# A change to a kernel

A Trainium2 kernel in raw Bass. Each change is traced through the code before it is run; then its result is given, and at the end why.

## The inputs

The reference program's inputs, by name, type and shape:

~~~text
x: float32 [64, 128, 256]
ctx_1024: float32 [64, 128, 256]
mask_Bx1xSxS2_ik1: int32 [64, 1, 128, 128]
L0_attn_Wq: float32 [256, 1024]
L0_attn_Wk: float32 [256, 1024]
L0_attn_Wv: float32 [256, 1024]
L0_attn_Wo: float32 [1024, 256]
L0_attn_rel_bias: float32 [32, 16]
L0_attn_h_bias: float32 [32, 16]
L0_attn_v_bias: float32 [32, 16]
L0_xattn_w_q: float32 [256, 256]
L0_xattn_w_k: float32 [256, 256]
L0_xattn_w_v: float32 [256, 256]
L0_xattn_w_o: float32 [256, 256]
L0_ffn_Ws: float32 [256, 8]
L0_ffn_bs: float32 [8]
L0_ffn_W1: float32 [8, 256, 1024]
L0_ffn_b1: float32 [8, 1024]
L0_ffn_W2: float32 [8, 1024, 256]
L0_ffn_b2: float32 [8, 256]
L1_attn_W_qkv: float32 [256, 768]
L1_attn_b_qkv: float32 [768]
L1_attn_W_proj: float32 [256, 256]
L1_attn_b_proj: float32 [256]
L1_xattn_W_out: float32 [256, 256]
L1_xattn_b_out: float32 [256]
L1_ffn_gate_w: float32 [16, 256]
L1_ffn_w_gate: float32 [16, 256, 128]
L1_ffn_w_up: float32 [16, 256, 128]
L1_ffn_w_down: float32 [16, 128, 256]
L1_ffn_sw_gate: float32 [256, 128]
L1_ffn_sw_up: float32 [256, 128]
L1_ffn_sw_down: float32 [128, 256]
~~~

## The kernel

This version passes the check below. Parts that the changes do not touch are left out, as marked.

~~~python
from contextlib import ExitStack
import concourse.bass as bass
from concourse import mybir
from concourse.alu_op_type import AluOpType as ALU
ACT = mybir.ActivationFunctionType
AX = mybir.AxisListType
F32 = mybir.dt.float32
BF16 = mybir.dt.bfloat16
I32 = mybir.dt.int32
U32 = mybir.dt.uint32
F32R = mybir.dt.float32r
P = 128
NB = 64
D = 256
DC = D // P
UNITS = NB // 2
HEADS = 16
GH = 8
EPS = 1e-5
MASKED = -1e30
BIG = 3.0e38
# ... lines 22 to 25 left out
        self.per = {}
    def done(self, kind):
        self.n[kind] = self.n.get(kind, 0) + 1
    def count(self, kind, ahead=0, scale=1):
        base = scale * (self.n.get(kind, 0) + ahead)
        if self.i is None:
            return base
        return self.i * (scale * self.per.get(kind, 0)) + base
    def half(self, kind, which):
        base = (self.n.get(kind, 0) + 1 - which) // 2
        if self.i is None:
            return base
        return self.i * (self.per.get(kind, 0) // 2) + base
    def enter(self, i, body, kinds):
        self.i = i
        self.per = {}
# ... lines 42 to 65 left out
        self.made.append(self.nc.alloc_semaphore(name=f"{self.tag}_{n}"))
# ... lines 67 to 73 left out
        self.nc, self.ctx, self.tag = nc, ctx, tag
        self.semaphores = ctx.enter_context(Semaphores(nc, tag))
    def sb(self, n, shape, dt=F32):
        return self.ctx.enter_context(self.nc.sbuf_tensor(f"{self.tag}_{n}", shape, dt))
    def pb(self, n, shape=(P, 512), dt=F32):
        return self.ctx.enter_context(self.nc.psum_tensor(f"{self.tag}_{n}", list(shape), dt))
    def sem(self, n):
        return self.semaphores(n)
def wait(eng, sem, value):
    if isinstance(value, int) and value <= 0:
        return
    eng.wait_ge(sem, value)
def token_rows(t, first, n):
    return t[bass.ds(first, n), :, :].rearrange("b p c -> p b c")
def load_split(nc, tag, parts, plain):
    with ExitStack() as ctx:
        sem = ctx.enter_context(Semaphores(nc, tag))
        full = [ctx.enter_context(nc.sbuf_tensor(f"{tag}_full{n}", list(high.shape), F32)) for n, (high, _, _) in enumerate(parts)]
# ... lines 92 to 104 left out
            def _(dve):
                for n, (high, _, sources) in enumerate(parts):
                    dve.wait_ge(loaded[n], 16 * len(sources))
                    nc.vector.tensor_copy(high.bitcast(F32R), full[n][tuple(slice(None) for _ in high.shape)]).then_inc(highs_made, 1)
            @block.gpsimd
            def _(pool):
                for n, (high, low, _) in enumerate(parts):
                    pool.wait_ge(highs_made, n + 1)
                    nc.gpsimd.tensor_tensor(low.bitcast(F32R), full[n][tuple(slice(None) for _ in high.shape)], high, ALU.subtract).then_inc(lows_made, 1)
                pool.wait_ge(lows_made, len(parts))
def split_terms(weight, data):
    return [(weight[0], data[0]), (weight[0], data[1]), (weight[1], data[0])]
def attention_phase(nc, tag, kind, x_in, x_out, ctx_in, mask_in, ident, w, bias, qmask):
    own = kind == "self"
    HD = 64 if own else 16
    CW = GH * HD // P
    OC = HEADS * HD // P
    TILE = 64 if own else 32
    PER = TILE // HD
    scale = 1.0 if own else (0.25 if kind == "project" else 1.0 / 16.0)
    order = list(range(GH)) if own else [h for e in range(PER) for h in range(e, GH, PER)]
    npt, nmisc = (2, 1) if kind == "plain" else (1, 2)
    def unit(u, prev, nxt):
        o = 1 - u
        steps = []
# ... lines 130 to 172 left out
    def drain(u):
        steps = [("N", u, 3), ("T", u, 2, 0), ("V", u, 1), ("O", u, 1), ("T", u, 2, 1), ("WO", 0, False),
                 ("T", u, 3, 0), ("V", u, 2)]
        if own:
            steps.append(("O", u, 2))
        return steps + [("T", u, 3, 1), ("V", u, 3), ("O", u, 3), ("WO", 1, False)]
    pre = {"self": [("LN1", 0), ("LN2", 0), ("LNT", 0)] + [("QK", 0, c) for c in range(8)],
           "project": [("LDC", 0), ("LN1", 0), ("LN2", 0), ("LNT", 0), ("QP", 0), ("CT", 0), ("KP", 0)],
           "plain": [("LDC", 0), ("LN1", 0), ("LN2", 0), ("LNT", 0), ("CT", 0)]}[kind] + [("UNIT", 0), ("S", 0, 0)]
    if own:
        pre.append(("VP", 0, 0))
    post = drain(1)
    MISC = ("LNT", "CT", "QK", "QP", "KP", "VP", "WO")
    def splits(k):
        return k == "LNT" and kind != "plain" or k == "CT" and kind == "project"
    def kinds(s):
        k = [s[0]]
        if s[0] in MISC:
            k.append("MISC")
        if splits(s[0]):
            k.append("SPLIT")
        k += ["LINK"] * {"LN1": 2}.get(s[0], 0)
        return k
    def ran(wk, s):
        for k in kinds(s):
            wk.done(k)
    body = unit(1, True, True) + unit(0, True, True)
    first, last = unit(0, False, True) + body, unit(1, True, False)
    turns = (UNITS - 4) // 2
    with ExitStack() as ctx:
        sem = ctx.enter_context(Semaphores(nc, tag))
        def sb(n, shape, dt=F32):
            return ctx.enter_context(nc.sbuf_tensor(f"{tag}_{n}", shape, dt))
        def pb(n):
            return ctx.enter_context(nc.psum_tensor(f"{tag}_{n}", [P, 512], F32))
        xs = [sb(f"xs{u}", [P, 2, D]) for u in range(2)]
        xres = [sb(f"xres{b}", [P, D]) for b in range(2)]
        xout = [sb(f"xout{b}", [P, D]) for b in range(2)]
        xn = sb("xn", [P, 2, D])
        xnT = [sb(f"xnT_{part}", [P, DC, 2 * P]) for part in ("high", "low")]
        stats = sb("stats", [P, 2, 6])
        mv = sb("mv", [P, 2, 2])
        var = sb("var", [P, 2])
        rstd = sb("rstd", [P, 2])
        power = sb("power", [P, 2])
# ... lines 218 to 226 left out
            maskraw = sb("maskraw", [P, 2, P], I32)
            maskadd = [sb(f"maskadd{u}", [P, 2, P]) for u in range(2)]
        if kind == "project":
            cT = [sb(f"cT_{part}", [P, DC, 2 * P]) for part in ("high", "low")]
        prob = [sb(f"prob{g}", [P, GH, P]) for g in range(4)]
        nmax = [sb(f"nmax{g}", [P, GH]) for g in range(4)]
        rsum = [sb(f"rsum{g}", [P, GH]) for g in range(4)]
        rinv = [sb(f"rinv{g}", [P, GH]) for g in range(4)]
        probT = [[sb(f"probT{g}{j}", [P, 4, P]) for j in range(2)] for g in range(2)]
        oT = [sb(f"oT_{part}", [P, OC, P]) for part in ("high", "low")]
        s_ps = [[pb(f"s{g}{j}") for j in range(2)] for g in range(2)]
        t_ps = [pb(f"t{j}") for j in range(npt)]
        m_ps = [pb(f"m{j}") for j in range(nmisc)]
        o_ps = pb("o")
        s_x = [sem(f"x_loaded{u}") for u in range(2)]
        s_c = [sem(f"ctx_loaded{u}") for u in range(2)]
        s_mk = sem("mask_loaded")
        s_xres = [sem(f"xres_loaded{b}") for b in range(2)]
        s_out = [sem(f"x_stored{b}") for b in range(2)]
        s_scores = sem("scores_made")
        s_less = sem("score_heads_biased")
        s_exp = sem("prob_heads_made")
        s_rinv = sem("row_sums_inverted")
        s_norm = sem("prob_halves_normed")
        s_pt = sem("prob_halves_transposed")
        s_ptc = sem("prob_halves_copied")
        s_pv = sem("group_outputs_made")
        s_ohigh = sem("output_highs_made")
        s_osplit = sem("outputs_split")
        s_vc = sem("values_spread")
        s_zero = sem("value_zeros_set")
        s_mfull = [sem(f"misc{j}_full") for j in range(nmisc)]
        s_mfree = [sem(f"misc{j}_free") for j in range(nmisc)]
        s_var = sem("variances_made")
        s_rstd = sem("rstd_made")
        s_ln = sem("norms_made")
        s_mkd = sem("masks_converted")
        s_xb = [sem(f"xres_biased{b}") for b in range(2)]
        s_high = sem("high_parts_made")
        s_chain = sem("vector_chain")
        s_pow = sem("power_set")
        s_fence = sem("fence")
        def misc(wk):
            m = wk.n.get("MISC", 0) % nmisc
            if nmisc == 1:
                return 0, wk.count("MISC")
            return m, wk.half("MISC", m)
        def misc_made(wk, back=1):
            n = wk.n["MISC"] - back
            m = n % nmisc
            if nmisc == 1:
                return 0, wk.count("MISC", 1 - back)
            base = n // 2 + 1
            return m, base if wk.i is None else wk.i * (wk.per["MISC"] // 2) + base
        def kj(h):
            return (h // 2, h % 2) if own else (h % 4, h // 4)
        def half_heads(half):
            hs = order[4 * half:4 * half + 4]
            return slice(hs[0], hs[-1] + 1, hs[1] - hs[0])
        def places(t):
            return t[:, :, 0:PER * PER:PER + 1, :]
        with nc.Block() as block:
# ... lines 289 to 314 left out
                def hold(sem_, value):
                    wait(pool, sem_, value)
                    pool.sem_inc(s_fence, 1)
                def load_xres(b, seq):
                    pool.dma_start(xres[b][:, :], token_rows(x_in, seq, 1).rearrange("p b c -> p (b c)")).then_inc(s_xres[b], 16)
# ... lines 320 to 342 left out
                            nc.gpsimd.tensor_tensor(xres[b][:, :], xres[b][:, :], w["bout"][:, :], ALU.add).then_inc(s_xb[b], 1)
# ... lines 344 to 357 left out
                def wait_made(wk, *names):
                    for name in names:
                        mb, n = misc_made(wk, wk.n["MISC"] - made_at[name])
                        wait(pe, s_mfree[mb], n)
                def begin(wk):
                    m, used = misc(wk)
                    wait(pe, s_mfree[m], used)
                    return m
# ... lines 366 to 458 left out
            def flat_part(pair, part, c0=0, n=DC):
                return pair[part][:, c0:c0 + n, :].rearrange("p c t -> p (c t)").bitcast(F32R)
            def o_chunks(s):
                return (CW * (s[2] % 2), CW) if own else (0, OC)
            def full(wk, eng, s):
                m, used = misc(wk)
                eng.wait_ge(s_mfull[m], used + 1)
                return m
# ... lines 467 to 501 left out
            def _(dve):
                def hold(sem_, value):
                    wait(dve, sem_, value)
                    dve.sem_inc(s_fence, 1)
                def link(wk, ins, nth):
                    ins.then_inc(s_chain, 1)
                    hold(s_chain, wk.count("LINK", nth))
                if kind == "project":
                    dve.wait_ge(s_zero, 2)
                def emit(wk, s):
                    k = s[0]
                    if k == "S":
                        u, g = s[1], s[2]
                        hold(s_scores, wk.count("S", 1))
                        for h in order:
                            kk, j = kj(h)
                            if own:
                                add = bias[:, (g % 2) * GH + h, :]
                            else:
                                add = maskadd[u][:, g // 2, :]
                            nc.vector.tensor_tensor_reduce(out=prob[g][:, h, :], in0=s_ps[g % 2][j][:, P * kk:P * kk + P], in1=add,
                                                           scale=-scale, scalar=BIG, op0=ALU.add, op1=ALU.min,
                                                           accum_out=nmax[g][:, h:h + 1]).then_inc(s_less, 1)
# ... lines 525 to 549 left out
                    elif k == "O":
                        c0, n = o_chunks(s)
                        dve.wait_ge(s_ohigh, wk.count("O", 1))
                        nc.vector.tensor_tensor(flat_part(oT, 1, c0, n), o_ps[:, 0:P * n],
                                                oT[0][:, c0:c0 + n, :].rearrange("p c t -> p (c t)"), ALU.subtract).then_inc(s_osplit, 1)
                    elif splits(k):
                        m, _ = misc(wk)
                        dve.wait_ge(s_high, wk.count("SPLIT", 1))
                        pair = xnT if k == "LNT" else cT
                        nc.vector.tensor_tensor(flat_part(pair, 1), m_ps[m][:, :],
                                                pair[0][:, :, :].rearrange("p c t -> p (c t)"), ALU.subtract).then_inc(s_mfree[m], 1)
                    elif k == "QK":
# ... lines 562 to 564 left out
                        nc.vector.tensor_copy(dst[:, ch:ch + 2, :].rearrange("p c t -> p (c t)"), m_ps[m][:, :]).then_inc(s_mfree[m], 1)
                    elif k == "QP" or k == "LNT" and kind == "plain":
# ... lines 567 to 570 left out
                        ins.then_inc(s_mfree[m], 1)
                    elif k == "KP":
                        m = full(wk, dve, s)
                        nc.vector.tensor_copy(kT[s[1]][:, :, :].rearrange("p c t -> p (c t)"), m_ps[m][:, :]).then_inc(s_mfree[m], 1)
                    elif k == "VP" and not own:
                        m = full(wk, dve, s)
                        nc.vector.tensor_copy(places(vv[s[1]]), m_ps[m][:, :].rearrange("p (a e d) -> p a e d", e=PER, d=HD)).then_inc(s_mfree[m], 1)
                    elif k == "WO":
                        m = full(wk, dve, s)
                        b = s[1]
                        if kind == "plain":
                            wait(dve, s_xb[b], wk.half("WO", b) + 1)
                        else:
                            wait(dve, s_xres[b], 16 * (wk.half("WO", b) + 1))
                        wait(dve, s_out[b], 16 * wk.half("WO", b))
# ... lines 586 to 591 stand in the diff
    NT = ROWS * len(tables_in)
    W3 = 3 * HEADS
    with ExitStack() as ctx:
        onehot = ctx.enter_context(nc.sbuf_tensor("bias_onehot", [NT, P, P], BF16))
        table = ctx.enter_context(nc.sbuf_tensor("bias_table", [NT, HEADS], F32))
        rest = [ctx.enter_context(nc.sbuf_tensor(f"bias_rest{i}", [NT, HEADS], F32)) for i in range(2)]
        parts = ctx.enter_context(nc.sbuf_tensor("bias_parts", [NT, 3, HEADS], BF16))
        ps = [ctx.enter_context(nc.psum_tensor(f"bias_ps{j}", [P, 512], F32)) for j in range(2)]
        loaded = ctx.enter_context(nc.semaphore("bias_loaded"))
        split = ctx.enter_context(nc.semaphore("bias_split"))
        made = ctx.enter_context(nc.semaphore("bias_made"))
        summed = ctx.enter_context(nc.semaphore("bias_summed"))
        with nc.Block() as block:
            @block.sync
            def _(sp):
                for t, src in enumerate(tables_in):
                    sp.dma_start(table[ROWS * t:ROWS * t + ROWS, :], src).then_inc(loaded, 16)
                sp.dma_start(onehot[:, :, :], onehot_in).then_inc(loaded, 16)
            @block.vector
            def _(dve):
                dve.wait_ge(loaded, 16 * (len(tables_in) + 1))
                left = table
                for n in range(3):
                    nc.vector.tensor_copy(parts[:, n, :], left[:, :]).then_inc(split, 1)
                    dve.wait_ge(split, 2 * n + 1)
                    if n < 2:
                        nc.vector.tensor_tensor(rest[n][:, :], left[:, :], parts[:, n, :], ALU.subtract).then_inc(split, 1)
# ... lines 619 to 635 left out
def linear_phase(nc, x_in, x_out, ident, w_in, b_in, const):
    NX = 4
    HC = 8
    with ExitStack() as ctx:
        ph = Phase(nc, ctx, "linear")
        sb, pb, sem = ph.sb, ph.pb, ph.sem
# ... lines 642 to 646 left out
        xs = [sb(f"xs{j}", [P, 2, D]) for j in range(NX)]
        xn = sb("xn", [P, 2, D])
        xnT = sb("xnT", [P, DC, 2 * P])
        stats = sb("stats", [P, 2, 6])
        mv = sb("mv", [P, 2, 2])
        var = sb("var", [P, 2])
        rstd = sb("rstd", [P, 2])
        power = sb("power", [P, 2])
        qb = sb("qb", [P, DC * 2 * P])
        qe = sb("qe", [P, DC * 2 * P])
        qT = [sb(f"qT{u}", [P, DC, 2 * P]) for u in range(2)]
# ... lines 658 to 660 left out
        kk = [[sb(f"k{u}{b}", [P, D]) for b in range(2)] for u in range(2)]
# ... lines 662 to 667 left out
        BANKS = ("LNT", "Q", "K0", "K1", "KV0", "KV1", "AT0", "AT1")
        bank = {k: pb(k) for k in BANKS}
        full = {k: sem(f"{k}_full") for k in BANKS}
        free = {k: sem(f"{k}_free") for k in BANKS}
        s_w, s_one, s_pow = sem("weights_loaded"), sem("ones_set"), sem("power_set")
        s_x = [sem(f"x_loaded{j}") for j in range(NX)]
        s_out = [sem(f"x_stored{b}") for b in range(2)]
        s_var, s_rstd, s_ln = sem("variances_made"), sem("rstd_made"), sem("norms_made")
        s_qb, s_qe, s_q = sem("q_biased"), sem("q_exp_made"), sem("q_made")
        s_kb, s_ke, s_k = sem("k_biased"), sem("k_exp_made"), sem("k_made")
        s_sum, s_chain, s_fence = sem("x_summed"), sem("vector_chain"), sem("fence")
# ... lines 679 to 686 left out
        pre = [("LN1", 0), ("LN2", 0), ("LNT",), ("LN1", 1), ("Q", 0), ("K0", 0), ("LN2", 1), ("K1", 0)]
        first = sum((unit(t, True, True) for t in range(NX)), [])
        body = first
        turns = UNITS // NX - 2
        last = sum((unit(t, t < NX - 1, t < NX - 2) for t in range(NX)), [])
        def kinds(s):
            return [s[0]] + ["LINK"] * {"LN1": 2, "AT0": 2, "AT1": 2}.get(s[0], 0)
        def ran(wk, s):
            for k in kinds(s):
                wk.done(k)
# ... lines 697 to 699 left out
        with nc.Block() as block:
# ... lines 701 to 707 left out
                def emit(wk, s):
                    if s[0] == "LN1":
                        wait(sp, s_sum, wk.count("LN1", 1 - NX, 2))
                        sp.dma_start(xs[s[1]][:, :, :], token_rows(x_in, wk.count("LN1", scale=2), 2)).then_inc(s_x[s[1]], 16)
                    ran(wk, s)
# ... lines 713 to 795 left out
            def _(dve):
# ... lines 797 to 801 left out
                def hold(sem_, value):
                    dve.wait_ge(sem_, value)
                    dve.sem_inc(s_fence, 1)
                def link(wk, ins, nth):
                    ins.then_inc(s_chain, 1)
                    hold(s_chain, wk.count("LINK", nth))
                def emit(wk, s):
# ... lines 809 to 854 left out
                    elif k in ("AT0", "AT1"):
# ... lines 856 to 861 left out
                        ins = nc.vector.tensor_tensor(att[b][:, :].rearrange("p (c h d) -> p c h d", c=DC, h=HC),
# ... lines 863 to 870 left out
    E = n_exp
# ... lines 872 to 876 left out
        ph = Phase(nc, ctx, "route")
        sb, pb, sem = ph.sb, ph.pb, ph.sem
        ws = sb("ws", [P, DC, E])
        bs = sb("bs", [P, E])
        low = sb("lower", [P, P], BF16)
        ones = sb("ones", [P, P], BF16)
# ... lines 883 to 904 left out
        def unit(u, nxt):
            return ([("LN1", 1 - u)] if nxt else []) + [("LN2", u), ("T", u), ("L", u)]
# ... lines 907 to 909 left out
        def kinds(s):
            return [s[0]] + ["LINK"] * {"LN1": 2}.get(s[0], 0)
        def ran(wk, s):
            for k in kinds(s):
                wk.done(k)
# ... lines 915 to 922 left out
                def emit(wk, s):
                    k = s[0]
                    if k == "LN1":
                        u = s[1]
                        wait(sp, s_ln, wk.count(k, -1))
                        sp.dma_start(xs[u][:, :, :], token_rows(x_in, wk.count(k, 0, Q), Q)).then_inc(s_x[u], 16)
                    ran(wk, s)
# ... lines 930 to 973 left out
            def _(act):
                def emit(wk, s):
                    k = s[0]
                    if k == "T":
                        for c in range(DC):
                            act.wait_ge(s_t, wk.count(k, 0, 2) + (c + 1))
                            nc.scalar.activation(xnT[:, c, :, :].rearrange("p b t -> p (b t)"), tps[c][:, :], ACT.Copy).then_inc(s_tc, 1)
                    ran(wk, s)
                run_units(act, emit, kinds, pre, first, body, turns, last, [])
# ... lines 983 to 985 left out
                def link(wk, ins, nth):
                    ins.then_inc(s_chain, 1)
                    dve.wait_ge(s_chain, wk.count("LINK", nth))
                    dve.sem_inc(s_fence, 1)
# ... lines 990 to 1062 left out
            def _(act):
                act.wait_ge(s_exl, 1)
                nc.scalar.activation(ex[:, :, :], less[:, :, :], ACT.Exp).then_inc(s_exd, 1)
# ... lines 1066 to 1233 left out
        def kinds(s):
            return [s[0]]
# ... lines 1236 to 1404 left out
def moe_phase(nc, x_in, x_out, ident, gate_in, lows, highs, n_exp):
# ... lines 1406 to 1410 left out
    with ExitStack() as ctx:
# ... lines 1412 to 1487 left out
        def kinds(s):
            return [s[0]] + ["LINK"] * LINKS.get(s[0], 0)
        def ran(wk, s):
            for k in kinds(s):
                wk.done(k)
        with nc.Block() as block:
            @block.sync
            def _(sp):
                sp.dma_start(gate[:, :], gate_in).then_inc(s_gw, 16)
                def emit(wk, s):
                    if s[0] == "LN1":
                        u = s[1]
                        wait(sp, s_acc, wk.count("DN", -(X + 1)))
                        sp.dma_start(xs[u][:, :, :], token_rows(x_in, wk.count("LN1", 0, Q), Q)).then_inc(s_x[u], 16)
                    ran(wk, s)
                run_units(sp, emit, kinds, pre, first, body, turns, last, post)
# ... lines 1504 to 1602 left out
            def _(dve):
# ... lines 1604 to 1611 left out
                def hold(sem_, value):
                    dve.wait_ge(sem_, value)
                    dve.sem_inc(s_fence, 1)
                def link(wk, ins, nth):
                    ins.then_inc(s_chain, 1)
                    hold(s_chain, wk.count("LINK", nth))
                def emit(wk, s):
# ... lines 1619 to 1670 left out
                    elif k == "DN":
# ... lines 1672 to 1677 left out
                        if e < X - 1:
                            base = xs[u] if e == 0 else acc[u]
                            for b in range(Q):
                                ins = nc.vector.scalar_tensor_tensor(acc[u][:, b, :], dps[b // 2][:, D * (b % 2):D * (b % 2) + D],
                                                                     comb[u][:, b, e:e + 1], base[:, b, :], ALU.mult, ALU.add)
                        else:
                            for j in range(2):
                                ins = nc.vector.tensor_tensor(acc[u][:, 2 * j:2 * j + 2, :].rearrange("p b d -> p (b d)"), dps[j][:, :],
# ... lines 1686 to 1693 left out
def build(nc, a):
    def scratch(name, shape, dt=F32):
        return nc.dram_tensor(name, shape, dt).ap()
    x1 = scratch("x_after_attn0", (NB, P, D))
    x2 = scratch("x_after_xattn0", (NB, P, D))
    x4 = scratch("x_after_linear", (NB, P, D))
    x5 = scratch("x_after_xattn1", (NB, P, D))
    mask = a["mask_Bx1xSxS2_ik1"].rearrange("b o q k -> (b o) q k")
    with ExitStack() as ctx:
        def sb(n, shape, dt=F32, c=ctx):
            return c.enter_context(nc.sbuf_tensor(n, shape, dt))
        ident = sb("ident", [P, P])
        qmask = sb("qmask", [P, 4])
        with ExitStack() as inner:
            qkv = [sb(f"wqkv_{part}", [P, DC, 3072], c=inner) for part in ("high", "low")]
            wo = [sb(f"wo_{part}", [P, 8, D], c=inner) for part in ("high", "low")]
            bias = sb("bias", [P, HEADS, P], c=inner)
            every = (slice(None),) * 3
            parts = []
            for n, name in enumerate(("L0_attn_Wq", "L0_attn_Wk", "L0_attn_Wv")):
                cols = slice(1024 * n, 1024 * n + 1024)
                parts.append((qkv[0][:, :, cols], qkv[1][:, :, cols], [(every, a[name].rearrange("(c p) n -> p c n", p=P))]))
            parts.append((wo[0][:, :, :], wo[1][:, :, :], [(every, a["L0_attn_Wo"].rearrange("(c p) n -> p c n", p=P))]))
            load_split(nc, "attn0_weights", parts, [(ident[:, :], a["eye"]), (qmask[:, :], a["head_rows"])])
            bias_phase(nc, a["bucket_onehot"], [a["L0_attn_rel_bias"], a["L0_attn_h_bias"], a["L0_attn_v_bias"]], bias)
            attention_phase(nc, "attn0", "self", a["x"], x1, None, None, ident[:, :], {"qkv": qkv, "o": wo}, bias, None)
        xw = {}
        with ExitStack() as inner:
            parts = []
            for k, name in (("QP", "xw_qT"), ("KP", "xw_kT"), ("VP", "xw_vT"), ("o", "xw_oT")):
# ... lines 1724 to 1730 stand in the diff
        rows = lambda t: t.rearrange("b p d -> (b p) d")
        with ExitStack() as inner:
            prob = sb("prob", [P, NB, E0], c=inner)
            index = sb("index", [P, E0, CAP // P], U32, c=inner)
            value = sb("value", [P, E0, CAP // P], c=inner)
            route_phase(nc, x2, xn3, ident[:, :], a["L0_ffn_Ws"], a["L0_ffn_bs"], a, prob, index, value, E0, CAP)
            expert_phase(nc, rows(x2), rows(xn3), ident[:, :], a["L0_ffn_W1"], a["ffn_b1"], a["L0_ffn_W2"], a["L0_ffn_b2"],
                         index, value, E0, CAP, F0)
        x3 = x2
        linear_phase(nc, x3, x4, ident[:, :], a["L1_attn_W_qkv"], a["L1_attn_b_qkv"], a["head_blocks"])
        E1 = a["L1_ffn_w_gate"].shape[0]
        with ExitStack() as inner:
            pw = {"o": [sb(f"pw_o_{part}", [P, DC, D], c=inner) for part in ("high", "low")], "bout": sb("pw_bout", [P, D], c=inner)}
# ... lines 1744 to 1750 stand in the diff
            load_moe_weights(nc, a, lows, highs)
            moe_phase(nc, x5, a["out"], ident[:, :], a["L1_ffn_gate_w"], lows, highs, E1)
def buckets(rel):
    import numpy as np
    nb, exact, far = 16, 8, 128
    rp = np.abs(rel)
    f = np.maximum(rp, 1).astype(np.float32)
    large = exact + (np.log(f / np.float32(exact)) / np.float32(np.log(far / exact)) * np.float32(nb - exact)).astype(np.int32)
    return (rel > 0).astype(np.int32) * nb + np.where(rp < exact, rp, np.minimum(large, nb - 1))
def constants():
    import numpy as np
    bf16 = mybir.dt.np(BF16)
    pos = np.arange(P)
    q, k = pos[:, None], pos[None, :]
    per = P // 32
# ... lines 1766 to 1770 left out
    rows = (pos % 64) // 16
# ... lines 1772 to 1799 left out
~~~

## The check

Each version is built for the chip and then run in the instruction-level simulator with its race detector on. The run must end, and the outputs must be finite and agree with the reference within bounds. A version can fail by a data race, a semaphore race, a deadlock, NaN or inf, wrong values, a read of memory that it has not written, or a refusal by the build. The simulator fills memory that was never written with NaN and refuses most reads of bytes that still belong to an earlier tile. The race detector takes semaphore waits and drains, with what follows from them, as order. Queue order serves between TensorE's matmuls and transposes, except in the row-tile case below; on another engine it does not order a compute instruction's write after an earlier compute instruction's read, whatever the distance. It also counts as data races, when nothing orders them, two engines on one PSUM bank and 32-partition quadrant, reads included; two matmuls from different row tiles of one tiling mode into one bank and quadrant; and two Pool instructions in which different Q7 cores both read or both write the same 16 partitions, the cores being counted from each operand's start partition. A wait on an engine's compute instruction covers its earlier compute instructions. Most reads of SBUF or PSUM bytes last written under another tensor's name are refused, padding included.

## Change 1, to the kernel above

~~~diff
--- before.py
+++ after.py
@@ -586,6 +586,416 @@
                         nc.vector.tensor_tensor(xout[b][:, :], m_ps[m][:, 0:D], xres[b][:, :], ALU.add).then_inc(s_mfree[m], 1)
                     ran(wk, s)
                 run_units(dve, emit, kinds, pre, first, body, turns, last, post)
+def cross_phase(nc, tag, kind, x_in, x_out, ctx_in, mask_in, ident, w, qmask):
+    project = kind == "project"
+    HD = 16
+    TILE = 32
+    PER = TILE // HD
+    OC = HEADS * HD // P
+    scale = 0.25 if project else 1.0 / 16.0
+    order = [h for e in range(PER) for h in range(e, GH, PER)]
+    npt, nmisc = (1, 2) if project else (2, 1)
+    def unit(u, prev, nxt):
+        o = 1 - u
+        steps = []
+        if project:
+            f = [[[("VP", u)], [], []], [[("LNT", o)], [], [("QP", o)]], [[("CT", o)], [], [("KP", o)]], [[], [], []]]
+        else:
+            f = [[[("VC", u)], [], []], [[], [], []], [[("LNT", o)], [], [("CT", o)]], [[], [], []]]
+        if not nxt:
+            f = [[[s for s in part if s[0] in ("VP", "VC")] for part in slot] for slot in f]
+        for g in range(4):
+            ago = [(u, g - k) if g >= k else (o, g - k + 4) for k in range(3)]
+            live = [prev or g >= k for k in range(3)]
+            steps.append(("B", u, g))
+            if live[1]:
+                steps.append(("T", *ago[1], 0))
+            if live[2]:
+                steps.append(("V", *ago[2]))
+            steps.append(("E", u, g, 0))
+            if prev and g in (0, 2):
+                steps.append(("WO", g // 2, True))
+            if g == 0 and nxt:
+                steps += [("LN1", o), ("LDC", o)]
+            steps += f[g][0]
+            if live[1]:
+                steps.append(("T", *ago[1], 1))
+            steps += f[g][1]
+            if live[2] and ago[2][1] % 2:
+                steps.append(("O", *ago[2]))
+            steps.append(("E", u, g, 1))
+            if g == 0 and nxt:
+                steps.append(("LN2", o))
+            if g < 3:
+                steps.append(("S", u, g + 1))
+            elif nxt:
+                steps += [("UNIT", o), ("S", o, 0)]
+            steps += f[g][2]
+        return steps
+    def drain(u):
+        return [("T", u, 3, 0), ("V", u, 2), ("WO", 0, False), ("T", u, 3, 1), ("V", u, 3), ("O", u, 3), ("WO", 1, False)]
+    pre = [("LDC", 0), ("LN1", 0), ("LN2", 0), ("LNT", 0)] + ([("QP", 0), ("CT", 0), ("KP", 0)] if project else [("CT", 0)])
+    pre += [("UNIT", 0), ("S", 0, 0)]
+    post = drain(1)
+    MISC = ("LNT", "CT", "QP", "KP", "VP", "WO")
+    def splits(k):
+        return project and k in ("LNT", "CT")
+    def kinds(s):
+        k = [s[0]]
+        if s[0] in MISC:
+            k.append("MISC")
+        if splits(s[0]):
+            k.append("SPLIT")
+        k += ["LINK"] * {"LN1": 2, "O": 1}.get(s[0], 0)
+        return k
+    def ran(wk, s):
+        for k in kinds(s):
+            wk.done(k)
+    body = unit(1, True, True) + unit(0, True, True)
+    first, last = unit(0, False, True) + body, unit(1, True, False)
+    turns = (UNITS - 4) // 2
+    with ExitStack() as ctx:
+        ph = Phase(nc, ctx, tag)
+        sb, pb, sem = ph.sb, ph.pb, ph.sem
+        xs = [sb(f"xs{u}", [P, 2, D]) for u in range(2)]
+        xres = [sb(f"xres{b}", [P, D]) for b in range(2)]
+        xout = [sb(f"xout{b}", [P, D]) for b in range(2)]
+        xn = sb("xn", [P, 2, D])
+        xnT = [sb(f"xnT_{part}", [P, DC, 2 * P]) for part in ("high", "low")]
+        stats = sb("stats", [P, 2, 6])
+        mv = sb("mv", [P, 2, 2])
+        var = sb("var", [P, 2])
+        rstd = sb("rstd", [P, 2])
+        power = sb("power", [P, 2])
+        qT = [sb(f"qT{u}", [P, 4, DC, 2 * P]) for u in range(2)]
+        kT = [sb(f"kT{u}", [P, DC, 2 * P]) for u in range(2)]
+        cs = [sb(f"cs{u}", [P, 2, D]) for u in range(2)]
+        vv = [sb(f"v{u}", [P, 2 * HEADS // PER, PER * PER, HD]) for u in range(2)]
+        ones = sb("ones", [P, PER * PER, HD])
+        maskraw = sb("maskraw", [P, 2, P], I32)
+        maskadd = [sb(f"maskadd{u}", [P, 2, P]) for u in range(2)]
+        if project:
+            cT = [sb(f"cT_{part}", [P, DC, 2 * P]) for part in ("high", "low")]
+        prob = [sb(f"prob{g}", [P, GH, P]) for g in range(4)]
+        nmax = [sb(f"nmax{g}", [P, GH]) for g in range(4)]
+        probT = [[sb(f"probT{g}{j}", [P, 4, P]) for j in range(2)] for g in range(2)]
+        sinv = sb("sinv", [P, OC * P])
+        oN = sb("oN", [P, OC * P])
+        oT = [sb(f"oT_{part}", [P, OC, P]) for part in ("high", "low")]
+        s_ps = [[pb(f"s{g}{j}") for j in range(2)] for g in range(2)]
+        t_ps = [pb(f"t{j}") for j in range(npt)]
+        m_ps = [pb(f"m{j}") for j in range(nmisc)]
+        o_ps = pb("o")
+        s_x = [sem(f"x_loaded{u}") for u in range(2)]
+        s_c = [sem(f"ctx_loaded{u}") for u in range(2)]
+        s_mk = sem("mask_loaded")
+        s_xres = [sem(f"xres_loaded{b}") for b in range(2)]
+        s_out = [sem(f"x_stored{b}") for b in range(2)]
+        s_scores = sem("scores_made")
+        s_less = sem("score_heads_biased")
+        s_sub = sem("prob_halves_lowered")
+        s_exp = sem("prob_halves_made")
+        s_pt = sem("prob_halves_transposed")
+        s_ptc = sem("prob_halves_copied")
+        s_pv = sem("group_outputs_made")
+        s_onorm = sem("outputs_normed")
+        s_ohigh = sem("output_highs_made")
+        s_olow = sem("output_lows_made")
+        s_vc = sem("values_spread")
+        s_zero = sem("value_zeros_set")
+        s_one = sem("ones_set")
+        s_mfull = [sem(f"misc{j}_full") for j in range(nmisc)]
+        s_mfree = [sem(f"misc{j}_free") for j in range(nmisc)]
+        s_var = sem("variances_made")
+        s_rstd = sem("rstd_made")
+        s_ln = sem("norms_made")
+        s_mkd = sem("masks_converted")
+        s_xb = [sem(f"xres_biased{b}") for b in range(2)]
+        s_high = sem("high_parts_made")
+        s_chain = sem("vector_chain")
+        s_pow = sem("power_set")
+        s_fence = sem("fence")
+        def misc(wk):
+            m = wk.n.get("MISC", 0) % nmisc
+            if nmisc == 1:
+                return 0, wk.count("MISC")
+            return m, wk.half("MISC", m)
+        def misc_made(wk, back=1):
+            n = wk.n["MISC"] - back
+            m = n % nmisc
+            if nmisc == 1:
+                return 0, wk.count("MISC", 1 - back)
+            base = n // 2 + 1
+            return m, base if wk.i is None else wk.i * (wk.per["MISC"] // 2) + base
+        def half_heads(half):
+            hs = order[4 * half:4 * half + 4]
+            return slice(hs[0], hs[-1] + 1, hs[1] - hs[0])
+        def places(t):
+            return t[:, :, 0:PER * PER:PER + 1, :]
+        with nc.Block() as block:
+            @block.sync
+            def _(sp):
+                def emit(wk, s):
+                    if s[0] == "LN1":
+                        u = s[1]
+                        wait(sp, s_ln, wk.count("LN1", -1))
+                        sp.dma_start(xs[u][:, :, :], token_rows(x_in, wk.count("LN1", scale=2), 2)).then_inc(s_x[u], 16)
+                        wait(sp, s_mkd, wk.count("LN1"))
+                        sp.dma_start(maskraw[:, :, :], token_rows(mask_in, wk.count("LN1", scale=2), 2)).then_inc(s_mk, 16)
+                    if s[0] == "LDC":
+                        u = s[1]
+                        wait(sp, s_pv, wk.count("V"))
+                        if not project:
+                            wait(sp, s_vc, wk.count("VC"))
+                        sp.dma_start(cs[u][:, :, :], token_rows(ctx_in, wk.count("LDC", scale=2), 2)).then_inc(s_c[u], 16)
+                    ran(wk, s)
+                run_units(sp, emit, kinds, pre, first, body, turns, last, post)
+            @block.gpsimd
+            def _(pool):
+                nc.gpsimd.memset(power[:, :], -0.5).then_inc(s_pow, 1)
+                nc.gpsimd.memset(ones[:, :, :], 0.0).then_inc(s_one, 1)
+                for u in range(2):
+                    nc.gpsimd.memset(vv[u][:, :, :, :], 0.0).then_inc(s_zero, 1)
+                pool.wait_ge(s_one, 1)
+                nc.gpsimd.memset(ones[:, 0:PER * PER:PER + 1, :], 1.0).then_inc(s_one, 1)
+                pool.wait_ge(s_zero, 2)
+                pool.wait_ge(s_pow, 1)
+                def hold(sem_, value):
+                    wait(pool, sem_, value)
+                    pool.sem_inc(s_fence, 1)
+                def load_xres(b, seq):
+                    pool.dma_start(xres[b][:, :], token_rows(x_in, seq, 1).rearrange("p b c -> p (b c)")).then_inc(s_xres[b], 16)
+                for b in range(2):
+                    load_xres(b, b)
+                def emit(wk, s):
+                    k = s[0]
+                    ran(wk, s)
+                    if k == "LN1":
+                        wait(pool, s_var, wk.count("LN1"))
+                        nc.gpsimd.tensor_tensor(rstd[:, :], var[:, :], power[:, :], ALU.pow).then_inc(s_rstd, 1)
+                    elif k == "VC":
+                        u = s[1]
+                        pool.wait_ge(s_c[u], 16 * wk.half("VC", 1 - u))
+                        hold(s_pv, wk.count("V", -3))
+                        nc.gpsimd.tensor_copy(places(vv[u]), cs[u][:, :, :].rearrange("p b (a e d) -> p (b a) e d", e=PER, d=HD)).then_inc(s_vc, 1)
+                    elif k == "B":
+                        g = s[2]
+                        for half in range(2):
+                            wait(pool, s_less, wk.count("B", -1, GH) + 4 * half + 4)
+                            hs = half_heads(half)
+                            nc.gpsimd.tensor_tensor(prob[g][:, hs, :], prob[g][:, hs, :], nmax[g][:, hs].unsqueeze(2).to_broadcast([P, 4, P]),
+                                                    ALU.subtract).then_inc(s_sub, 1)
+                        if g in (0, 2) and not project:
+                            b = g // 2
+                            wait(pool, s_xres[b], 16 * (wk.half("WO", b) + 1))
+                            nc.gpsimd.tensor_tensor(xres[b][:, :], xres[b][:, :], w["bout"][:, :], ALU.add).then_inc(s_xb[b], 1)
+                    elif k == "WO":
+                        b = s[1]
+                        m, n = misc_made(wk)
+                        hold(s_mfree[m], n)
+                        pool.dma_start(token_rows(x_out, wk.count("WO", -1), 1).rearrange("p b c -> p (b c)"),
+                                       xout[b][:, :]).then_inc(s_out[b], 16)
+                        if s[2]:
+                            load_xres(b, wk.count("WO", 1))
+                run_units(pool, emit, kinds, pre, first, body, turns, last, post)
+                for b in range(2):
+                    pool.wait_ge(s_out[b], 16 * UNITS)
+            @block.tensor
+            def _(pe):
+                made_at = {}
+                def wait_made(wk, *names):
+                    for name in names:
+                        mb, n = misc_made(wk, wk.n["MISC"] - made_at[name])
+                        wait(pe, s_mfree[mb], n)
+                def begin(wk):
+                    m, used = misc(wk)
+                    wait(pe, s_mfree[m], used)
+                    return m
+                pe.wait_ge(s_one, 2)
+                def emit(wk, s):
+                    k = s[0]
+                    if k in MISC:
+                        made_at[k] = wk.n.get("MISC", 0)
+                    if k == "UNIT":
+                        wait_made(wk, *(("QP", "KP") if project else ("LNT", "CT")))
+                    elif k == "S":
+                        u, g = s[1], s[2]
+                        b = g // 2
+                        wait(pe, s_less, wk.count("S", -1, GH))
+                        for kk in range(4):
+                            for j in range(2):
+                                rows = slice(64 * j, 64 * j + 64)
+                                cols = slice(P * b, P * b + P)
+                                mm = nc.tensor.matmul(s_ps[g % 2][j][:, P * kk:P * kk + P], qT[u][rows, kk, g % 2, cols], kT[u][rows, g % 2, cols],
+                                                      start=True, stop=True)
+                        mm.then_inc(s_scores, 1)
+                    elif k == "T":
+                        g, half = s[2], s[3]
+                        wait(pe, s_exp, wk.count("T", 1))
+                        wait(pe, s_ptc, wk.count("T", 1 - npt))
+                        for i, h in enumerate(order[4 * half:4 * half + 4]):
+                            mm = nc.tensor.transpose(t_ps[half % npt][:, P * i:P * i + P], prob[g][:, h, :], ident)
+                        mm.then_inc(s_pt, 1)
+                    elif k == "V":
+                        u, g = s[1], s[2]
+                        wait(pe, s_ptc, wk.count("V", 1, 2))
+                        if g % 2 == 0:
+                            wait(pe, s_onorm, wk.count("O"))
+                        if not project:
+                            wait(pe, s_vc, wk.count("VC"))
+                        for col, sums in ((0, False), (OC * P, True)):
+                            for i, h in enumerate(order):
+                                at, e = TILE * (h // PER), h % PER
+                                if sums:
+                                    v = ones[:, PER * e:PER * e + PER, :]
+                                else:
+                                    v = vv[u][:, (HEADS * (g // 2) + GH * (g % 2) + h) // PER, PER * e:PER * e + PER, :]
+                                mm = nc.tensor.matmul(o_ps[at:at + TILE, col + P * (g % 2):col + P * (g % 2) + P], v.rearrange("p x d -> p (x d)"),
+                                                      probT[g % 2][i // 4][:, i % 4, :], start=(e == 0), stop=(e == PER - 1))
+                        mm.then_inc(s_pv, 1)
+                    elif k == "LNT":
+                        m = begin(wk)
+                        wait(pe, s_ln, wk.count("LNT", 1))
+                        for c in range(DC):
+                            for b in range(2):
+                                mm = nc.tensor.transpose(m_ps[m][:, D * c + P * b:D * c + P * b + P], xn[:, b, P * c:P * c + P], ident)
+                        mm.then_inc(s_mfull[m], 1)
+                    elif k == "CT":
+                        m = begin(wk)
+                        u = s[1]
+                        wait(pe, s_c[u], 16 * (wk.half("CT", u) + 1))
+                        for c in range(DC):
+                            for b in range(2):
+                                mm = nc.tensor.transpose(m_ps[m][:, D * c + P * b:D * c + P * b + P], cs[u][:, b, P * c:P * c + P], ident)
+                        mm.then_inc(s_mfull[m], 1)
+                    elif k in ("QP", "KP"):
+                        m = begin(wk)
+                        wait_made(wk, "CT" if k == "KP" else "LNT")
+                        for c2 in range(2):
+                            terms = [(wt, x, c) for c in range(DC) for wt, x in split_terms(w[k], cT if k == "KP" else xnT)]
+                            for n, (wt, x, c) in enumerate(terms):
+                                mm = nc.tensor.matmul(m_ps[m][:, D * c2:D * c2 + D], wt[:, c, P * c2:P * c2 + P].bitcast(F32R),
+                                                      x[:, c, :].bitcast(F32R), start=(n == 0), stop=(n == len(terms) - 1))
+                        mm.then_inc(s_mfull[m], 1)
+                    elif k == "VP":
+                        m = begin(wk)
+                        for b in range(2):
+                            terms = [(wt, x, c) for c in range(DC) for wt, x in split_terms(w["VP"], cT)]
+                            for n, (wt, x, c) in enumerate(terms):
+                                mm = nc.tensor.matmul(m_ps[m][:, D * b:D * b + D], x[:, c, P * b:P * b + P].bitcast(F32R), wt[:, c, 0:D].bitcast(F32R),
+                                                      start=(n == 0), stop=(n == len(terms) - 1))
+                        mm.then_inc(s_mfull[m], 1)
+                    elif k == "WO":
+                        m = begin(wk)
+                        wait(pe, s_olow, wk.count("O"))
+                        terms = [(wt, x, c) for c in range(OC) for wt, x in split_terms(w["o"], oT)]
+                        for n, (wt, x, c) in enumerate(terms):
+                            mm = nc.tensor.matmul(m_ps[m][:, 0:D], x[:, c, :].bitcast(F32R), wt[:, c, :].bitcast(F32R),
+                                                  start=(n == 0), stop=(n == len(terms) - 1))
+                        mm.then_inc(s_mfull[m], 1)
+                    ran(wk, s)
+                run_units(pe, emit, kinds, pre, first, body, turns, last, post)
+            def flat_part(pair, part):
+                return pair[part][:, :, :].rearrange("p c t -> p (c t)").bitcast(F32R)
+            def full(wk, eng, s):
+                m, used = misc(wk)
+                eng.wait_ge(s_mfull[m], used + 1)
+                return m
+            @block.scalar
+            def _(act):
+                if project:
+                    act.wait_ge(s_zero, 2)
+                def emit(wk, s):
+                    k = s[0]
+                    if k == "E":
+                        g, half = s[2:]
+                        wait(act, s_sub, wk.count("E", 1))
+                        hs = half_heads(half)
+                        nc.scalar.activation(prob[g][:, hs, :], prob[g][:, hs, :], ACT.Exp, scale=-1.0).then_inc(s_exp, 1)
+                    elif k == "T":
+                        g, half = s[2], s[3]
+                        wait(act, s_pt, wk.count("T", 1))
+                        nc.scalar.activation(probT[g % 2][half][:, :, :].rearrange("p h q -> p (h q)"), t_ps[half % npt][:, :], ACT.Copy).then_inc(s_ptc, 1)
+                    elif k == "O":
+                        wait(act, s_onorm, wk.count("O", 1))
+                        nc.scalar.activation(flat_part(oT, 0), oN[:, :], ACT.Copy).then_inc(s_ohigh, 1)
+                    elif splits(k):
+                        m = full(wk, act, s)
+                        nc.scalar.activation(flat_part(xnT if k == "LNT" else cT, 0), m_ps[m][:, :], ACT.Copy).then_inc(s_high, 1)
+                    elif k == "CT" or k == "KP":
+                        m = full(wk, act, s)
+                        nc.scalar.activation(kT[s[1]][:, :, :].rearrange("p c t -> p (c t)"), m_ps[m][:, :], ACT.Copy).then_inc(s_mfree[m], 1)
+                    elif k == "QP" or k == "LNT":
+                        m = full(wk, act, s)
+                        for mk in range(4):
+                            ins = nc.scalar.activation(qT[s[1]][:, mk, :, :].rearrange("p c t -> p (c t)"), m_ps[m][:, :], ACT.Copy,
+                                                       scale=qmask[:, mk:mk + 1])
+                        ins.then_inc(s_mfree[m], 1)
+                    elif k == "VP":
+                        m = full(wk, act, s)
+                        nc.scalar.activation(places(vv[s[1]]), m_ps[m][:, :].rearrange("p (a e d) -> p a e d", e=PER, d=HD), ACT.Copy).then_inc(s_mfree[m], 1)
+                    ran(wk, s)
+                run_units(act, emit, kinds, pre, first, body, turns, last, post)
+            @block.vector
+            def _(dve):
+                def hold(sem_, value):
+                    wait(dve, sem_, value)
+                    dve.sem_inc(s_fence, 1)
+                def link(wk, ins, nth):
+                    ins.then_inc(s_chain, 1)
+                    hold(s_chain, wk.count("LINK", nth))
+                def emit(wk, s):
+                    k = s[0]
+                    if k == "S":
+                        u, g = s[1], s[2]
+                        hold(s_scores, wk.count("S", 1))
+                        for h in order:
+                            nc.vector.tensor_tensor_reduce(out=prob[g][:, h, :], in0=s_ps[g % 2][h // 4][:, P * (h % 4):P * (h % 4) + P],
+                                                           in1=maskadd[u][:, g // 2, :], scale=-scale, scalar=BIG, op0=ALU.add, op1=ALU.min,
+                                                           accum_out=nmax[g][:, h:h + 1]).then_inc(s_less, 1)
+                    elif k == "LN1":
+                        u = s[1]
+                        wait(dve, s_x[u], 16 * (wk.half("LN1", u) + 1))
+                        for b in range(2):
+                            ins = nc.vector.bn_stats(stats[:, b, :], xs[u][:, b, :])
+                        link(wk, ins, 1)
+                        for b in range(2):
+                            ins = nc.vector.bn_aggr(mv[:, b, :], stats[:, b, :])
+                        link(wk, ins, 2)
+                        nc.vector.tensor_scalar_add(var[:, :], mv[:, :, 1], EPS).then_inc(s_var, 1)
+                        wait(dve, s_mk, wk.count("LN1", 1, 16))
+                        nc.vector.tensor_scalar(maskadd[u][:, :, :], maskraw[:, :, :], 0, MASKED, ALU.is_equal, ALU.mult).then_inc(s_mkd, 1)
+                    elif k == "LN2":
+                        u = s[1]
+                        wait(dve, s_rstd, wk.count("LN2", 1))
+                        for b in range(2):
+                            ins = nc.vector.tensor_scalar(xn[:, b, :], xs[u][:, b, :], mv[:, b, 0:1], rstd[:, b:b + 1],
+                                                          ALU.subtract, ALU.mult)
+                        ins.then_inc(s_ln, 1)
+                    elif k == "O":
+                        dve.wait_ge(s_pv, wk.count("V"))
+                        link(wk, nc.vector.reciprocal(sinv[:, :], o_ps[:, OC * P:2 * OC * P]), 1)
+                        nc.vector.tensor_tensor(oN[:, :], o_ps[:, 0:OC * P], sinv[:, :], ALU.mult).then_inc(s_onorm, 1)
+                        dve.wait_ge(s_ohigh, wk.count("O", 1))
+                        nc.vector.tensor_tensor(flat_part(oT, 1), oN[:, :], oT[0][:, :, :].rearrange("p c t -> p (c t)"),
+                                                ALU.subtract).then_inc(s_olow, 1)
+                    elif splits(k):
+                        m, _ = misc(wk)
+                        dve.wait_ge(s_high, wk.count("SPLIT", 1))
+                        pair = xnT if k == "LNT" else cT
+                        nc.vector.tensor_tensor(flat_part(pair, 1), m_ps[m][:, :],
+                                                pair[0][:, :, :].rearrange("p c t -> p (c t)"), ALU.subtract).then_inc(s_mfree[m], 1)
+                    elif k == "WO":
+                        m = full(wk, dve, s)
+                        b = s[1]
+                        if project:
+                            wait(dve, s_xres[b], 16 * (wk.half("WO", b) + 1))
+                        else:
+                            wait(dve, s_xb[b], wk.half("WO", b) + 1)
+                        wait(dve, s_out[b], 16 * wk.half("WO", b))
+                        nc.vector.tensor_tensor(xout[b][:, :], m_ps[m][:, 0:D], xres[b][:, :], ALU.add).then_inc(s_mfree[m], 1)
+                    ran(wk, s)
+                run_units(dve, emit, kinds, pre, first, body, turns, last, post)
 def bias_phase(nc, onehot_in, tables_in, bias):
     KB = 8
     ROWS = 32
@@ -1724,7 +2134,7 @@
                 xw[k] = [sb(f"xw_{k}_{part}", [P, DC, D], c=inner) for part in ("high", "low")]
                 parts.append((*(t[:, :, :] for t in xw[k]), [((slice(None),) * 3, a[name].rearrange("(c p) n -> p c n", p=P))]))
             load_split(nc, "xattn0_weights", parts, [])
-            attention_phase(nc, "xattn0", "project", x1, x2, a["ctx_1024"], mask, ident[:, :], xw, None, qmask[:, :])
+            cross_phase(nc, "xattn0", "project", x1, x2, a["ctx_1024"], mask, ident[:, :], xw, qmask[:, :])
         E0, F0 = a["L0_ffn_Ws"].shape[1], a["L0_ffn_W1"].shape[2]
         CAP = NB * P // E0
         xn3 = scratch("x_normed_for_experts", (NB, P, D))
@@ -1744,7 +2154,7 @@
             load_split(nc, "xattn1_weights",
                        [(*(t[:, :, :] for t in pw["o"]), [((slice(None),) * 3, a["xw_out"].rearrange("(c p) n -> p c n", p=P))])],
                        [(pw["bout"][:, :], a["L1_xattn_b_out"].rearrange("(a n) -> a n", a=1).to_broadcast([P, D]))])
-            attention_phase(nc, "xattn1", "plain", x4, x5, a["ctx_1024"], mask, ident[:, :], pw, None, qmask[:, :])
+            cross_phase(nc, "xattn1", "plain", x4, x5, a["ctx_1024"], mask, ident[:, :], pw, qmask[:, :])
         with ExitStack() as inner:
             highs, lows = ([sb(f"w{n}_{part}", shape, c=inner) for n, shape in
                             (("gate", [P, DC, E1 + 1, P]), ("up", [P, DC, E1 + 1, P]), ("down", [P, E1 + 1, D]))] for part in ("high", "low"))
~~~

### Trace

1. Hunks in order.
 - Hunk 1 adds `cross_phase`. It has new buffers `ones`, `sinv`, `oN`; `rsum`, `rinv` and the norm step are not used. PSUM: `s_ps` 4 banks, `t_ps`, `m_ps`, `o_ps`. New semaphores `s_sub`, `s_onorm`, `s_olow`, `s_one`. New step `B` on Pool (subtract the row minimum; in the plain kind also add `bout` to `xres`). `QP`, `KP`, `VP` evacuation goes to ScalarE.
 - Hunk 2 calls it for xattn0 ("project").
 - Hunk 3 calls it for xattn1 ("plain").

2. PSUM budget: 4 + (1+2 or 2+1) + 1 = 8 banks, the whole PSUM. `OC = 16*16//128 = 2`, so in `o_ps` columns 0..255 hold outputs and 256..511 hold sums: one 2 KiB bank.

3. Does `start=(e == 0)` for the sums spoil the outputs in the same bank? The Trainium skill's PSUM page says a first matmul clears bits, not data, over the bank and the written quadrants. In the loop `for col, sums`, all eight output matmuls finish their e=0/e=1 pairs before any sum starts. In each quadrant e=0 sets bits on columns `P*(g%2)` and e=1 adds. The sums then clear bits only and do the same. Four 32-row tiles cover all 128 partitions, so the reciprocal reads written words. Closed by the loop nesting.

4. Values. `prob` holds -scale*(s+mask), `nmax` its minimum; Pool leaves `prob - nmax >= 0`, and `ACT.Exp, scale=-1.0` gives exp(x - max). For PER=2 `order` is 0,2,4,6,1,3,5,7; `half_heads(0)` is slice(0,7,2), the first four `s_less` increments, matching `count("B", -1, GH) + 4*half + 4`. `ones[:, 0:4:3, :]` puts 1 in places 0 and 3, the layout of `vv`, so each row's sum lands beside its output. `pe.wait_ge(s_one, 2)` covers it, since Pool waits 1 before the second memset. GpSimd touches SBUF operands only. Closed.

5. O chain. DVE waits `s_pv`, takes the reciprocal, `link`s (LINK 1 is counted in `kinds`), multiplies, increments `s_onorm`; ACT copies to `oT[0]`; DVE waits `s_ohigh` and subtracts. Is rewriting `oN` after DVE's own subtract ordered? Next `O` waits `s_pv` of a V that follows a `WO` on PE: O(u,1) in g=3, WO 0 in the next g=0 waits `s_olow`, V(.,3) in g=1, then O. So `s_pv` carries it, as well as the rewrite of `oT` after WO's reads. `V` with g even waits `s_onorm, count("O")`, so no PE write meets a DVE read of `o_ps`. Closed.

6. `VP` now on ACT, and the project V has no wait for it. VP(u) is in g=0; V(u,0) in g=2 waits `s_ptc, count("V", 1, 2)`, whose copies T(u,0,*) follow VP on ACT. A wait on an engine's compute instruction covers its earlier compute instructions. Rewriting `vv[u]` waits the PE's VP via `full`, after V(u,3) of two units back. Closed.

7. `s_mfree` now takes increments from ACT and DVE. Each use of a bank begins with `wait(pe, s_mfree[m], used)`, so increments n and n+1 are serialized through PE. The project body has 14 MISC steps, even, so bank parity holds. Closed.

8. Plain VC: `pool.wait_ge(s_c[u], 16 * wk.half("VC", 1 - u))` after `ran`. For u=0, n=1: (1+1-1)//2 = 0, one short of the load. Is `cs[0]` read too early? Pool's B(u,0) before it waits `s_less`, from S(u,0), whose PE side passed UNIT, which waits CT's `s_mfree`; PE CT waited the full `s_c[u]`. The load is ordered before VC that way. `hold(s_pv, count("V", -3))` gives 4k-4 in unit k: every V through unit k-2. `LDC` waits `s_pv` and `s_vc`. Closed.

9. Order of prob: S(o,g) on DVE follows `s_scores`; PE's T(u,g) precedes that S, and T followed E and `s_sub`, so `prob` and `nmax` rewrites are ordered. Every engine walks the same list and each wait looks at earlier steps or the same step on another engine (`O`). No cycle seen.

10. Plain `xres`. Pool in B:
 `if g in (0, 2) and not project:` … `wait(pool, s_xres[b], 16 * (wk.half("WO", b) + 1))` then the add with `.then_inc(s_xb[b], 1)`.
 DVE in WO: `wait(dve, s_xb[b], wk.half("WO", b) + 1)`, then reads `xres[b]`.
 `steps.append(("B", u, g))` is unconditional, but `("WO", g // 2, True)` comes only `if prev`, later in the same g, for the previous unit. Which load does each add meet?
 - Unit 0, B(0,0): WO count 0, waits 16, adds to load 0; `s_xb[0]` = 1. No WO.
 - Unit 1, B(1,0): WO count still 0, waits 16, already met, adds to load 0 again; `s_xb[0]` = 2. Then WO 0 on DVE waits `s_xb[0] >= 1`; then Pool reloads.
 - Unit 2, B(2,0): WO half 1, waits 32, adds to load 1; `s_xb[0]` = 3. WO waits 2.
 - Unit 31: adds to load 30, `s_xb[0]` = 32. Drain WO waits 32, met, and reads load 31 with no add.
 For b=1, B(u,2) precedes WO 1 in g=2 with the same counts.

11. Is the add of B(k+1,0) ordered before DVE's read in WO(k) some other way? The `s_xb` wait asks for k+1, which B(k,0) supplied. The other chain is `s_mfull` from PE's WO, behind T(o,3,0) and V(o,2); these need E(o,3,0), hence B(o,3) at latest, an earlier Pool instruction. E(u,0,0) waits only the `s_sub` increment issued before the add, and PE has not reached T(u,0,0) at WO. `LN2`'s wait on `s_rstd` comes after WO. For b=1, T(u,1,0) reaches back to B(u,1) only. Nor does Pool wait on WO(k) before the add; its `hold(s_mfree[m], n)` comes after. So a Pool write and a DVE read of the same 128x256 `xres[b]` are unordered, from unit 1 on.

12. Even without a detector the sums would be off: sequences 0 and 1 get `bout` twice if the second add lands first, and 62 and 63 never. The `s_xb` counts do suffice, so no hang.

13. Ranking: the `xres` race between Pool's add and DVE's WO stands on every schedule and is met in xattn1's second unit, ahead of any comparison of outputs. The wrong residual bias is second. Nothing found in the project phase comes earlier. The forecast is a data race.

Verdict before the run: it fails with a data race (chance of passing: 6 in 100).

### Result

The version failed with a data race.

~~~text
RaceCondition: Single-core race (core 0)
WRITE(xattn1_xres0) without proper synchronization with prior op READ(xattn1_xres0) which is DVE instruction #7483, but this WRITE is only synchronized with DVE instructions through #7482.
Prior Instruction I-15780 : DVE TensorTensor wait:S[xattn1_xres_biased0]>=1 out=[dt.float32@xattn1_xout0_set:[[256, 128], [1, 256]]] in=[dt.float32@xattn1_m0_set:[[512, 128], [1, 256]], dt.float32@xattn1_xres0_set:[[256, 128], [1, 256]]] op=AluOpType.add  update:S[xattn1_misc0_free]++1
Current Instruction I-13851 :  PL TensorTensor wait:S[xattn1_xres_loaded0]>=16 out=[dt.float32@xattn1_xres0_set:[[256, 128], [1, 256]]] in=[dt.float32@xattn1_xres0_set:[[256, 128], [1, 256]], dt.float32@pw_bout_set:[[256, 128], [1, 256]]] op=AluOpType.add  update:S[xattn1_xres_biased0]++1
~~~

## Trying a fix

Steps 10 and 11 found it: I-13851 is unit 1's Pool add in `B`, still waiting only `xattn1_xres_loaded0` >= 16; I-15780, DVE #7483, is the first `WO` read. Each load needs one add, before its own `WO`; moving the add into Pool's `WO` step supplies both.

~~~diff
--- before.py
+++ after.py
@@ -786,10 +786,9 @@
                             nc.gpsimd.tensor_tensor(prob[g][:, hs, :], prob[g][:, hs, :], nmax[g][:, hs].unsqueeze(2).to_broadcast([P, 4, P]),
                                                     ALU.subtract).then_inc(s_sub, 1)
-                        if g in (0, 2) and not project:
-                            b = g // 2
-                            wait(pool, s_xres[b], 16 * (wk.half("WO", b) + 1))
-                            nc.gpsimd.tensor_tensor(xres[b][:, :], xres[b][:, :], w["bout"][:, :], ALU.add).then_inc(s_xb[b], 1)
                     elif k == "WO":
                         b = s[1]
+                        if not project:
+                            wait(pool, s_xres[b], 16 * wk.half("WO", b))
+                            nc.gpsimd.tensor_tensor(xres[b][:, :], xres[b][:, :], w["bout"][:, :], ALU.add).then_inc(s_xb[b], 1)
                         m, n = misc_made(wk)
                         hold(s_mfree[m], n)
~~~

On Pool `ran` precedes the step, so `half("WO", b)` already counts this `WO` and needs no `+ 1`. The add meets its own load, DVE waits for it through `s_xb`, and `hold(s_mfree[m], n)` orders the next load after DVE's read. The drain's `WO` steps now add to sequences 62 and 63. Pool waits only for a load issued earlier, so no cycle appears. The remaining risk is a hidden fault later in the plain phase. Chance of passing: 88 in 100.

The patched version passed the check.

The run confirms that the patch clears the race and that the outputs agree with the reference; the patched version was not run on a chip. It cures the fault: each load gets one add, between its own wait and DVE's `WO` read. It gives up the add's early place in `B`. `half("VC", 1 - u)` could be mended too: for u=0 it is one load short, with `B`'s chain supplying the order.

## Why change 1 failed

The deciding rule is in the check: a write on one engine and a read of the same bytes on another need waits, or what follows from them, that put one before the other, and a count that an earlier add already met does not order a later add before the read. The old kernel's condition for its Pool add is in left-out lines, so what protected it cannot be named. A chip would meet the fault too: the Trainium skill's architecture page calls unsynced access by independent engines a real hazard.

The trace in hindsight. Steps 10 and 11 decided it and hold. Step 12's second fault, sequences 62 and 63 without `bout`, comes from the same placement; in the patched version the drain's `WO` steps add to those loads. Step 10 stops short: from load 1 on, the `s_xb` count that DVE's `WO` waits for was met before that load was issued, and the plain `WO` has no other wait for the load, so DVE's read was not ordered after the load either. In the patched version the add waits for its load and DVE waits for that add, which orders both.

To carry over. When a read-modify-write of a double-buffered tile is hung on a step of a software pipeline, count which load its wait admits in the second unit, and check that it stands after the previous consumer and the reload, and before its own consumer. A consumer's count that an earlier trip's increment already meets orders nothing against the later write.
